# Layer-norm output of chunks 3 to 7 transposed by a DRAM bounce and VectorE 32×32 blocks in place of TensorE transposes

A Trainium2 kernel in raw Bass, reviewed for correctness before it was run.

## The reference

~~~python
import numpy as np
import jax
import jax.numpy as jnp
def _softmax(x, axis=-1):
    return jax.nn.softmax(x, axis=axis)
def _gelu(x):
    return jax.nn.gelu(x, approximate=True)
def _silu(x):
    return jax.nn.silu(x)
def _sigmoid(x):
    return jax.nn.sigmoid(x)
def _layernorm(x, axis=-1, eps=1e-05):
    m = jnp.mean(x, axis=axis, keepdims=True)
    v = jnp.var(x, axis=axis, keepdims=True)
    return (x - m) / jnp.sqrt(v + eps)
def _scatter_add(tgt, idx, src, axis=0):
    return tgt.at[idx].add(src)
def _segment_sum(src, seg, n):
    return jax.ops.segment_sum(src, seg, n)
kernel_name = 'mk_flamingo_gated_d1_seqx_r4_92af99'
def setup_inputs(seed: int=0):
    np.random.seed(seed)
    _w = jnp.asarray
    def _rec_inputs():
        import jax
        import jax.numpy as jnp
        _rk = jax.random.key(seed)
        x = -0.000125 + 0.9999 * jax.random.normal(jax.random.fold_in(_rk, 1), (4, 512, 512), jnp.float32)
        _lenS = 512 - jax.random.randint(jax.random.fold_in(_rk, 7), (4,), 0, max(1, 512 // 4) + 1, jnp.int32)
        _lenS2 = 512 - jax.random.randint(jax.random.fold_in(_rk, 8), (4,), 0, max(1, 512 // 4) + 1, jnp.int32)
        _ctx_2048P = jax.random.normal(jax.random.fold_in(_rk, 11), (4, 16, 512), jnp.float32)
        _ctx_2048c = jax.random.dirichlet(jax.random.fold_in(_rk, 511), 0.3 * jnp.ones((16,), jnp.float32), (4, 512))
        _ctx_2048t = jnp.einsum('bsk,bkd->bsd', _ctx_2048c, _ctx_2048P)
        _ctx_2048t = _ctx_2048t * jax.lax.rsqrt(jnp.mean(jnp.square(_ctx_2048t)) + 1e-12) * 0.953939
        ctx_2048 = -1.52775e-05 + 0.999936 * (_ctx_2048t + 0.3 * jax.random.normal(jax.random.fold_in(_rk, 611), (4, 512, 512), jnp.float32))
        _g = jax.random.normal(jax.random.fold_in(_rk, 9001), (2, 1), jnp.float32)
        _g = jnp.sign(_g) * jnp.maximum(jnp.abs(_g), 1.0) + (_g == 0) * 1.0
        g_xattn = _g[0]
        g_ffn = _g[1]
        return (x, ctx_2048, g_xattn, g_ffn)
    x, ctx_2048, g_xattn, g_ffn = _rec_inputs()
    def _L0_xattn_setup():
        import jax, jax.numpy as jnp
        import numpy as np
        B, S, D, H = (4, 1024, 512, 16)
        HD = D // H
        key = jax.random.key(seed)
        ks = jax.random.split(key, 12)
        sc = 1.0 / np.sqrt(D)
        inp = {'q': jax.random.normal(ks[0], (B, S, D), jnp.float32), 'k': jax.random.normal(ks[1], (B, S, D), jnp.float32), 'v': jax.random.normal(ks[2], (B, S, D), jnp.float32), 'Wq': jax.random.normal(ks[3], (D, D), jnp.float32) * sc, 'bq': jnp.zeros((D,), jnp.float32), 'Wk': jax.random.normal(ks[4], (D, D), jnp.float32) * sc, 'bk': jnp.zeros((D,), jnp.float32), 'Wv': jax.random.normal(ks[5], (D, D), jnp.float32) * sc, 'bv': jnp.zeros((D,), jnp.float32), 'Wo': jax.random.normal(ks[6], (D, D), jnp.float32) * sc, 'bo': jnp.zeros((D,), jnp.float32)}
        return inp
    _L0_xattn_all = _L0_xattn_setup()
    _L0_xattn_in = {k: v for k, v in _L0_xattn_all.items() if k in ('Wq', 'bq', 'Wk', 'bk', 'Wv', 'bv', 'Wo', 'bo')}
    del _L0_xattn_all
    def _L0_ffn_setup():
        import jax, jax.numpy as jnp
        import numpy as np
        key = jax.random.key(seed)
        k1, k2, k3, k4 = jax.random.split(key, 4)
        B, S, D_IN, D_OUT = (4, 1024, 512, 512)
        x = jax.random.normal(k1, (B, S, D_IN), dtype=jnp.float32)
        weight = jax.random.normal(k2, (D_OUT, D_IN), dtype=jnp.float32) * 0.02
        scale_weight = jax.random.uniform(k3, (D_OUT,), dtype=jnp.float32, minval=0.5, maxval=1.5)
        bias = jax.random.normal(k4, (D_OUT,), dtype=jnp.float32) * 0.02
        return {'x': x, 'weight': weight, 'scale_weight': scale_weight, 'bias': bias}
    _L0_ffn_all = _L0_ffn_setup()
    _L0_ffn_in = {k: v for k, v in _L0_ffn_all.items() if k in ('weight', 'scale_weight', 'bias')}
    del _L0_ffn_all
    return {'x': x, 'ctx_2048': ctx_2048, 'g_xattn': g_xattn, 'g_ffn': g_ffn, 'L0_xattn_Wq': _L0_xattn_in['Wq'], 'L0_xattn_bq': _L0_xattn_in['bq'], 'L0_xattn_Wk': _L0_xattn_in['Wk'], 'L0_xattn_bk': _L0_xattn_in['bk'], 'L0_xattn_Wv': _L0_xattn_in['Wv'], 'L0_xattn_bv': _L0_xattn_in['bv'], 'L0_xattn_Wo': _L0_xattn_in['Wo'], 'L0_xattn_bo': _L0_xattn_in['bo'], 'L0_ffn_weight': _L0_ffn_in['weight'], 'L0_ffn_scale_weight': _L0_ffn_in['scale_weight'], 'L0_ffn_bias': _L0_ffn_in['bias']}
def reference(x, ctx_2048, g_xattn, g_ffn, L0_xattn_Wq, L0_xattn_bq, L0_xattn_Wk, L0_xattn_bk, L0_xattn_Wv, L0_xattn_bv, L0_xattn_Wo, L0_xattn_bo, L0_ffn_weight, L0_ffn_scale_weight, L0_ffn_bias):
    import jax
    import jax.numpy as jnp
    def _L0_xattn_ref(q, k, v, Wq, bq, Wk, bk, Wv, bv, Wo, bo):
        import jax, jax.numpy as jnp
        import numpy as np
        B, S, D, H = (4, 1024, 512, 16)
        HD = D // H
        bs, sl, nf = q.shape
        Q = (q @ Wq.T + bq).reshape(bs, sl, H, HD)
        K = (k @ Wk.T + bk).reshape(bs, sl, H, HD)
        V = (v @ Wv.T + bv).reshape(bs, sl, H, HD)
        score = jnp.einsum('bshd,bsgd->bshg', Q, K)
        weight = jax.nn.softmax(score, axis=-1)
        attn = jnp.einsum('bshg,bsgd->bshd', weight, V).reshape(bs, sl, nf)
        return attn @ Wo.T + bo
    def _L0_ffn_ref(x, weight, scale_weight, bias):
        import jax, jax.numpy as jnp
        import numpy as np
        w = weight * scale_weight[:, None]
        out = jnp.einsum('bsi,oi->bso', x, w) + bias
        return out
    x = x + jnp.tanh(g_xattn[0]) * _L0_xattn_ref(_layernorm(x, axis=-1), ctx_2048, ctx_2048, L0_xattn_Wq, L0_xattn_bq, L0_xattn_Wk, L0_xattn_bk, L0_xattn_Wv, L0_xattn_bv, L0_xattn_Wo, L0_xattn_bo)
    x = x + jnp.tanh(g_ffn[0]) * _L0_ffn_ref(_layernorm(x, axis=-1), L0_ffn_weight, L0_ffn_scale_weight, L0_ffn_bias)
    return x
_drawn_inputs = setup_inputs
def setup_inputs(seed=0):
    import zlib
    import numpy as np
    out = dict(_drawn_inputs(seed))
    spreads = {'L0_xattn_bq': (0.0, 0.1),
     'L0_xattn_bk': (0.0, 0.1),
     'L0_xattn_bv': (0.0, 0.1),
     'L0_xattn_bo': (0.0, 0.1)}
    factors = {'L0_ffn_bias': 4.096}
    for name, (base, spread) in spreads.items():
        noise = np.random.default_rng([zlib.crc32(name.encode()), seed]).standard_normal(out[name].shape)
        drawn = base * np.exp(spread * noise) if base else spread * noise
        out[name] = jnp.asarray(drawn.astype(out[name].dtype))
    for name, factor in factors.items():
        out[name] = (out[name] * factor).astype(out[name].dtype)
    return out
~~~

## The kernel before

This version passed the check below.

Parts that the change does not touch are left out, as marked.

~~~python
from contextlib import ExitStack
import concourse.bass as bass
from concourse import mybir
F32 = mybir.dt.float32
F32R = mybir.dt.float32r
ALU = mybir.AluOpType
ACT = mybir.ActivationFunctionType
AXIS_X = mybir.AxisListType.X
P = 128
B, S, D = 4, 512, 512
H, HD = 16, 32
KC = D // P
QH = P // HD
TILES = 2
TOK = TILES * P
CHUNKS = B * S // TOK
PER_B = S // TOK
OCT = 8
OCTS = P // OCT
PAIRS = OCT // 2
HT = H * TILES
BANK = 512
GROUPS = QH
GT = TOK // GROUPS
ROWS = P // 2
ROW_TOK = OCT // 2
EIGHTS = GT // OCT
PAD = ROWS // HD
ACT_TOKENS = {0: 1, CHUNKS - 1: 2}
POOL_OCTS = 6
EPS = 1e-5
HI, LO = 0, 1
DMA = 16
MOVES = GROUPS * QH
V_SAVED = 4 * DMA
WARM = (12,)
def reached(engine, semaphore, value):
    if not (isinstance(value, int) and value <= 0):
        engine.wait_ge(semaphore, value)
def gated_attention_kernel(nc, x, ctx_t, g_attn, g_ffn, wq_t, bq, wk_t, bk, wv_t, bv, wo_t, bo,
                           wf_t, scale, bf, v_scratch, out):
    stack = ExitStack()
    with stack:
        def sb(name, shape, dt=F32):
            return stack.enter_context(nc.sbuf_tensor(name, shape, dt))
        def psum(name, banks=1):
            return stack.enter_context(nc.psum_tensor(name, [P, banks * BANK], F32))
        def sem(name):
            return stack.enter_context(nc.semaphore(name))
# ... lines 50 to 79 left out
        probs = sb("probs", [P, OCTS, 2, H])
        total = sb("total", [P, OCTS, 2])
        inv_total = sb("inv_total", [P, OCTS, 2])
        probs_t = sb("probs_t", [P, OCTS, HT])
        spread = sb("spread", [P, OCTS, HT, ROW_TOK])
        raw_spare = sb("raw_spare", [P, KC * D])
        late = sb("late", [P, 2, TOK * KC])
        x2_spare = sb("x2_spare", [P, TILES, D])
        wf_raw = sb("wf_raw", [P, KC, D // 2])
        attn_t = late[:, 0].rearrange("p (k n) -> p k n", k=KC)
        x2 = late[:, 1].rearrange("p (t n) -> p t n", t=TILES)
        spread_flat = spread[:].rearrange("p o h t -> p (o h t)")
        w_raw = [w.rearrange("p (k n) -> p k n", k=KC) for w in (
            spread_flat, raw_spare[:], late[:].rearrange("p a n -> p (a n)"))]
        acc = [psum(f"acc{i}") for i in range(2)]
        turn_ps = [psum(f"turn_ps{i}") for i in range(2)]
        score_ps = [psum(f"score_ps{i}") for i in range(2)]
        attn_ps = psum("attn_ps", 2)
        last_tile = ((acc[1], slice(0, D // 2)), (attn_ps, slice(D // 2, D)))
        biases_in, bv_in, consts_in = sem("biases_in"), sem("bv_in"), sem("consts_in")
        gates_in, scale_in = sem("gates_in"), sem("scale_in")
        x_in, res_in, ctx_in = sem("x_in"), sem("res_in"), sem("ctx_in")
        q_moved, k_moved, k_laid = sem("q_moved"), sem("k_moved"), sem("k_laid")
        q_saved = sem("q_saved")
        k_saved = sem("k_saved")
        v_saved, v_in = sem("v_saved"), sem("v_in")
        y_saved = [sem(f"y_saved{t}") for t in range(TILES)]
        y_spare_saved = sem("y_spare_saved")
        sp_passed, dve_passed, pe_passed = sem("sp_passed"), sem("dve_passed"), sem("pe_passed")
        zeroed, consts_made, gates_done, rows_scaled = (
            sem("zeroed"), sem("consts_made"), sem("gates_done"), sem("rows_scaled"))
        w_scaled, w_hi, w_lo = sem("w_scaled"), sem("w_hi"), sem("w_lo")
        v_mm, q_mm, k_mm, o_mm, f_mm = (sem(n) for n in ("v_mm", "q_mm", "k_mm", "o_mm", "f_mm"))
        score_mm, attn_mm, x1_turned, x2_turned = (
            sem(n) for n in ("score_mm", "attn_mm", "x1_turned", "x2_turned"))
        v_out, q_out, k_out, o_out, f_out, a_out = (
            sem(n) for n in ("v_out", "q_out", "k_out", "o_out", "f_out", "a_out"))
        x1_hi, x1_lo, x2_hi, x2_lo, ctx_hi, ctx_lo, at_hi, at_lo = (
            sem(n) for n in ("x1_hi", "x1_lo", "x2_hi", "x2_lo", "ctx_hi", "ctx_lo", "at_hi", "at_lo"))
        s_turned, s_peak, s_sub, s_exp, s_total, s_inv, s_probs, s_back = (
            sem(n) for n in ("s_turned", "s_peak", "s_sub", "s_exp", "s_total", "s_inv", "s_probs", "s_back"))
        spread_dve, spread_pool, spread_act = sem("spread_dve"), sem("spread_pool"), sem("spread_act")
        a_out_dve = sem("a_out_dve")
        n_stats = [sem(f"n{i}_stats") for i in (1, 2)]
        n_aggr = [sem(f"n{i}_aggr") for i in (1, 2)]
        n_eps = [sem(f"n{i}_eps") for i in (1, 2)]
        n_rstd = [sem(f"n{i}_rstd") for i in (1, 2)]
        n_done = [sem(f"n{i}_done") for i in (1, 2)]
        res_biased, x2_biased = sem("res_biased"), sem("x2_biased")
        q_scratch = nc.dram_tensor("q_scratch", (P, KC * TOK), F32, kind="Internal").ap()
        k_scratch = nc.dram_tensor("k_scratch", (P, KC * TOK), F32, kind="Internal").ap()
        x_rows = x.rearrange("b s d -> (b s) d")
        out_rows = out.rearrange("b s d -> (b s) d")
        def tiles_of(rows, c):
            return rows[bass.ds(c * TOK, TOK), :].rearrange("(t p) n -> p t n", p=P)
        def v_halves(c):
            return v_scratch[bass.ds(c * TOK, TOK), :].rearrange("(r n) d -> r n d", r=2)
        def by_rows(w):
            return w.rearrange("(k p) n -> p k n", p=P)
        W_ORDER = [("wk", wk_t, 0, (0, P, D // 2)), ("wv", wv_t, 2, (0, D // 2)), ("wq", wq_t, 1, (0, D // 2)),
                   ("wo", wo_t, 0, (0, D // 2)), ("wf", wf_t, 3, (0, D // 2))]
        WK, WV, WQ, WO, WF = range(len(W_ORDER))
        def piece(w, n, j):
            starts = (*W_ORDER[n][3], D)
# ... lines 144 to 158 left out
        def steps(engine, step, ahead=2):
            step(0)
            step(1)
            with engine.Fori(2, CHUNKS - ahead) as i:
                step(i)
            for i in range(CHUNKS - ahead, CHUNKS + 1):
                step(i)
        def exists(c):
            return not isinstance(c, int) or 0 <= c < CHUNKS
        def first(c):
            return isinstance(c, int) and c == 0
        def final(c):
            return isinstance(c, int) and c == CHUNKS - 1
        def late_f(c):
            return isinstance(c, int) and c == CHUNKS - 3
        def at_parts(c):
            return x2_parts if first(c) else xa_parts
        def shared_spread(c):
            return first(c) or final(c)
        def x2_of(c):
            return x2_spare if isinstance(c, int) and c == CHUNKS - 2 else x2
        def f_banks(c, t):
            if final(c) and t == TILES - 1:
                return last_tile
            if isinstance(c, int) and c >= CHUNKS - 3:
                return ((score_ps[t], slice(0, D)),)
            return ((acc[t], slice(0, D)),)
        def groups_of(c, tile, engine):
            each = GROUPS // TILES
            if not final(c):
                return range(tile * each, (tile + 1) * each) if engine == "act" else ()
            return (tile * each + (0 if engine == "act" else 1),)
        @block.sync
        def _(sp):
            def load_x(c):
                reached(sp, x1_turned, TILES * c)
                sp.sem_inc(sp_passed, 1)
                sp.dma_start(x_norm[:], tiles_of(x_rows, c)).then_inc(x_in, DMA)
            def load_res(c):
                reached(sp, o_out, TILES * c)
                sp.sem_inc(sp_passed, 1)
                sp.dma_start(x_res[:], tiles_of(x_rows, c)).then_inc(res_in, DMA)
            def load_ctx(c):
                reached(sp, ctx_lo, c)
                sp.sem_inc(sp_passed, 1)
                sp.dma_start(ctx_raw[:], ctx_t[:, bass.ds(c * TOK, TOK)].rearrange(
                    "(k p) n -> p k n", p=P)).then_inc(ctx_in, DMA)
            def save_q(c):
                sp.wait_ge(q_out, KC * (c + 1))
                reached(sp, q_moved, DMA * GROUPS * c)
                sp.sem_inc(sp_passed, 1)
# ... lines 210 to 218 left out
            def save_k(c):
                sp.wait_ge(k_out, KC * (c + 1))
                reached(sp, k_moved, DMA * GROUPS * c)
                sp.sem_inc(sp_passed, 1)
                sp.dma_start(k_scratch[:], k_t[:].rearrange("p t m n -> p (t m n)")).then_inc(k_saved, DMA)
            def load_k(c):
                sp.wait_ge(k_saved, DMA * (c + 1))
                sp.sem_inc(sp_passed, 1)
                reached(sp, k_laid, c)
                for t in range(GROUPS):
                    sp.dma_start(k_rows[HD * t:HD * (t + 1)].rearrange("p q m n -> p q (m n)"),
                                 k_scratch[:].rearrange("(q d) (t x) -> t d q x", q=QH, t=GROUPS)[t]
                                 ).then_inc(k_moved, DMA)
            def save_v(c):
                sp.wait_ge(v_out, TILES * (c + 1))
                sp.sem_inc(sp_passed, 1)
                for half in range(2):
                    for r in range(2):
                        part = 2 * half + r
                        sp.dma_start(v_halves(c)[r].rearrange("(t h n) d -> h n t d", t=TILES, h=2)[half],
                                     v_rows[HD * part:HD * (part + 1)]).then_inc(v_saved, DMA)
            def load_v(c):
                sp.wait_ge(v_saved, V_SAVED * (c + 1))
                reached(sp, attn_mm, 2 * c)
                sp.sem_inc(sp_passed, 1)
                for r in range(2):
                    sp.dma_start(v_keys[ROWS * r:ROWS * (r + 1)], v_halves(c)[r].rearrange(
                        "(o e) (g d) -> (e g) o d", e=ROW_TOK, d=HD)).then_inc(v_in, DMA)
            def save_y(c, tiles=range(TILES)):
                for t in tiles:
                    for n, (_, cols) in enumerate(f_banks(c, t)):
                        sp.wait_ge(f_out, TILES * c + t + n + 1)
                        sp.sem_inc(sp_passed, 1)
                        sp.dma_start(out_rows[bass.ds(c * TOK + P * t, P), cols], x2_of(c)[:, t, cols]
                                     ).then_inc(y_saved[t] if x2_of(c) is x2 else y_spare_saved, DMA)
            def load_w(n, j):
                _, w, slot, _ = W_ORDER[n]
# ... lines 256 to 297 left out
            def sync_step(i):
# ... lines 299 to 301 left out
                    save_y(i - 2, (0,))
                if exists(i):
                    load_res(i)
                if late_f(i - 2):
                    save_y(i - 2, (1,))
                if exists(i + 2):
                    load_ctx(i + 2)
                if exists(i + 1):
                    save_k(i + 1)
                    save_q(i + 1)
                    load_k(i + 1)
                    load_q(i + 1)
                if exists(i + 1):
                    save_v(i + 1)
                if exists(i - 1) and not late_f(i - 1):
                    save_y(i - 1)
                if exists(i + 1):
                    load_v(i + 1)
                if exists(i + 3):
                    load_x(i + 3)
            steps(sp, sync_step, ahead=3)
            sp.wait_ge(v_saved, V_SAVED * CHUNKS)
            for t in range(TILES):
                sp.wait_ge(y_saved[t], DMA * (CHUNKS - 1 + (len(last_tile) - 1 if t == TILES - 1 else 0)))
            sp.wait_ge(y_spare_saved, DMA * TILES)
        @block.tensor
        def _(pe):
            def bank_free(user, c, b):
                if user in ("v", "o", "f"):
                    pe.wait_ge({"v": v_out, "o": o_out, "f": f_out}[user], TILES * c + b + 1)
                elif user:
                    pe.wait_ge({"q": q_out, "k": k_out}[user], KC * c + 2 * (b + 1))
            def product(dst, left, right, low_ready=None, right_low_ready=None, right_low_last=False):
                mixed = ((LO, HI), (HI, LO)) if right_low_last else ((HI, LO), (LO, HI))
# ... lines 336 to 342 left out
                return last
            def rows_layer(parts, w, done, high_ready, low_ready=None, banks=lambda t: ((acc[t], slice(0, D)),),
                           tiles=range(TILES), w_low_ready=None):
                for t in tiles:
                    high_ready(t)
                    for n, (bank, cols) in enumerate(banks(t)):
                        product(bank[:, cols], lambda a, k: parts[:, a, k, P * t:P * (t + 1)],
                                lambda b, k: weights[w][:, b, k, cols],
                                (lambda: low_ready(t)) if low_ready and n == 0 else None,
                                w_low_ready if t == 0 else None, bool(w_low_ready)).then_inc(done, 1)
            def cols_layer(w, parts, done, prev, prev_c, w_new=None, low_ready=None, blocks=range(2)):
                for b in blocks:
                    bank_free(prev, prev_c, b)
                    for m in (2 * b, 2 * b + 1):
                        w_low_ready = None
                        if w_new is not None and P * m in W_ORDER[w_new][3]:
                            ready = pieces_to(w_new, W_ORDER[w_new][3].index(P * m))
                            pe.wait_ge(w_hi, ready)
                            def w_low_ready(ready=ready):
                                pe.wait_ge(w_lo, ready)
                        last = product(acc[b][:, TOK * (m % 2):TOK * (m % 2 + 1)],
                                       lambda a, k: weights[w][:, a, k, P * m:P * (m + 1)],
                                       lambda c, k: parts[:, c, k, :],
                                       w_low_ready, low_ready if m == 0 else None)
                    last.then_inc(done, 1)
            def turn(src, done, t):
                for k in range(KC):
                    last = pe.transpose(turn_ps[t][:, P * k:P * (k + 1)], src[:, t, P * k:P * (k + 1)], ident[:])
                last.then_inc(done, 1)
            def turn_x1(c, prev):
                for t in range(TILES):
                    pe.wait_ge(n_done[0], TILES * c + t + 1)
                    prev(t)
                    turn(x_norm, x1_turned, t)
            def turn_x2(c, prev, tiles=range(TILES)):
                for t in tiles:
                    pe.wait_ge(n_done[1], TILES * c + t + 1)
                    prev(t)
                    turn(x2_norm, x2_turned, t)
            def x1_read(c):
                return lambda t: pe.wait_ge(x1_lo, TILES * c + t + 1)
            def x2_read(c):
                return lambda t: pe.wait_ge(x2_lo, TILES * c + t + 1)
            def v_layer(c, prev="q", t_done=None):
                def high_ready(t):
# ... lines 388 to 392 left out
                rows_layer(ctx_parts, "wv", v_mm, high_ready,
                           w_low_ready=(lambda: pe.wait_ge(w_lo, pieces_to(WV, 1))) if first(c) else None)
            def q_layer(c, prev="k", prev_c=None, w_new=None, blocks=range(2)):
                if 0 in blocks:
                    pe.wait_ge(x1_lo, TILES * (c + 1))
                cols_layer("wq", xa_parts, q_mm, prev, c if prev_c is None else prev_c, w_new, blocks=blocks)
            def k_layer(c, prev, prev_c, blocks=range(2)):
# ... lines 400 to 448 left out
            def attend(c):
                pe.wait_ge(v_in, 2 * DMA * (c + 1))
                reached(pe, a_out, MOVES * c)
                for b, spread_done in enumerate((spread_dve, spread_pool)):
                    if shared_spread(c) and b == 0:
                        pe.wait_ge(spread_dve, c + 1)
                        pe.wait_ge(spread_act, 1 if first(c) else 2)
                    elif not shared_spread(c):
                        pe.wait_ge(spread_done, c + 1 if b == 0 else c)
                    pe.sem_inc(pe_passed, 1)
                    for eight in range(EIGHTS // 2 * b, EIGHTS // 2 * (b + 1)):
# ... lines 460 to 481 left out
            def tensor_step(i):
# ... lines 483 to 494 left out
                    v_layer(1)
                elif first(i - 1):
                    k_layer(2, "v", 1)
                    pe.wait_ge(w_lo, pieces_to(WO, 1))
                    o_layer(0, "k", 2)
                    q_layer(2, "o", 0)
                else:
                    o_layer(i - 1, "f", i - 2)
                    k_layer(i + 1, "o", i - 1)
                    q_layer(i + 1)
                attend(i)
                if exists(i - 1):
                    turn_x2(i - 1, x1_read(i + 1))
                    v_layer(i + 1)
                if exists(i - 1) and not late_f(i - 1):
                    if not exists(i - 2):
                        pe.wait_ge(w_lo, pieces_to(WF, 1))
                    f_layer(i - 1, "v", i + 1)
                if exists(i + 2):
                    turn_x1(i + 2, x2_read(i - 1) if exists(i - 1) else x1_read(i + 1))
            def last_tensor_step(i):
                late_f_tile(i - 2, 0, lambda: turn_x2(i - 2, x2_read(i - 3), (1,)))
                o_layer(i - 1, "o", i - 2)
                late_f_tile(i - 2, 1, lambda: turn_x2(i - 1, x2_read(i - 2), (0,)))
                late_f_tile(i - 1, 0, lambda: turn_x2(i - 1, x2_read(i - 2), (1,)))
                late_f_tile(i - 1, 1)
            steps(pe, tensor_step)
        @block.scalar
        def _(act):
            def high(dst, src):
                return nc.scalar.activation(dst, src, ACT.Identity)
            def turned_hi(parts, ready, done, c, free, tiles=range(TILES)):
                for t in tiles:
                    act.wait_ge(ready, TILES * c + t + 1)
                    free(t)
                    high(parts[:, HI, :, P * t:P * (t + 1)],
                         turn_ps[t][:].rearrange("p (k n) -> p k n", k=KC)).then_inc(done, 1)
            def x1_high(c):
                def free(t):
                    if exists(c - 2) and not first(c - 2):
                        act.wait_ge(o_mm, TILES * (c - 1))
                    else:
                        reached(act, q_mm, 2 * c)
                turned_hi(xa_parts, x1_turned, x1_hi, c, free)
            def x2_high(c, tiles=range(TILES)):
                def free(t):
                    reached(act, f_mm, TILES * (c - 1) + t + 1 if isinstance(c, int) and c > 0 else TILES * c)
                turned_hi(x2_parts, x2_turned, x2_hi, c, free, tiles)
            def ctx_high(c):
                act.wait_ge(ctx_in, DMA * (c + 1))
                reached(act, v_mm, 2 * c)
                high(ctx_parts[:, HI], ctx_raw[:]).then_inc(ctx_hi, 1)
            def exp(c):
                act.wait_ge(s_sub, c + 1)
                nc.scalar.activation(probs[:], probs[:], ACT.Exp).then_inc(s_exp, 1)
            def spread_some(c):
# ... lines 551 to 558 left out
                last.then_inc(spread_act, 1)
            def cols_bias(c, dst, bias, ready, taken, each, done, blocks):
                if 0 in blocks:
                    reached(act, taken, each * c)
                for m in [m for b in blocks for m in (2 * b, 2 * b + 1)]:
                    if m % 2 == 0:
                        act.wait_ge(ready, 2 * c + m // 2 + 1)
                    nc.scalar.activation(
                        dst[:, :, m, :],
                        acc[m // 2][:, TOK * (m % 2):TOK * (m % 2 + 1)].rearrange("p (t n) -> p t n", t=GROUPS),
                        ACT.Identity, bias=bias[:, m:m + 1]).then_inc(done, 1)
            def q_bias(c, blocks=range(2)):
                cols_bias(c, q_t, bq_col, q_mm, q_saved, DMA, q_out, blocks)
# ... lines 572 to 587 left out
            def attn_high(c, tile):
                if tile == 0 and not first(c):
                    act.wait_ge(q_mm, 2 * (c + 2) if exists(c + 1) else 2 * CHUNKS)
                if final(c):
                    act.wait_ge(a_out, MOVES * c + QH * (tile + 1))
                    act.wait_ge(a_out_dve, QH * (tile + 1))
                else:
                    act.wait_ge(a_out, MOVES * c + MOVES // TILES * (tile + 1))
                high(at_parts(c)[:, HI, :, P * tile:P * (tile + 1)],
                     attn_t[:, :, P * tile:P * (tile + 1)]).then_inc(at_hi, 1)
            def w_high(n, j):
# ... lines 599 to 601 left out
                else:
                    act.wait_ge(w_in[n, j], DMA)
                high(piece(weights[name][:, HI], n, j), raw_piece(n, j)).then_inc(w_hi, 1)
            ctx_high(0)
            for j in range(3):
# ... lines 607 to 625 left out
            def scalar_step(i):
# ... lines 627 to 639 left out
                if first(i):
                    q_bias(1, (1,))
                    act.wait_ge(q_out, KC * 2)
                    act.wait_ge(q_moved, DMA * GROUPS)
                    act.dma_start(q_scratch[:], q_t[:].rearrange("p t m n -> p (t m n)")).then_inc(q_saved, DMA)
# ... lines 645 to 669 left out
                x2_high(i - 1)
                attn_high(i, 0)
                lay_keys(i + 1)
                attn_copy(i, 1)
                attn_high(i, 1)
                if exists(i + 2):
                    ctx_high(i + 2)
            steps(act, scalar_step)
        @block.vector
        def _(dve):
            def low(dst, src, hi):
                return nc.vector.tensor_tensor(dst, src, hi.bitcast(F32), ALU.subtract)
            def turned_lo(parts, hi_done, done, c, tiles=range(TILES)):
                for t in tiles:
                    dve.wait_ge(hi_done, TILES * c + t + 1)
                    n = slice(P * t, P * (t + 1))
                    low(parts[:, LO, :, n], turn_ps[t][:].rearrange("p (k n) -> p k n", k=KC),
                        parts[:, HI, :, n]).then_inc(done, 1)
            def row_stats(which, src, c, t):
                if which == 0 and t == 0:
                    dve.wait_ge(x_in, DMA * (c + 1))
                if which == 1:
                    dve.wait_ge(o_out, TILES * c + t + 1)
                nc.vector.bn_stats(stats[which][:, t, :], src[:, t, :]).then_inc(n_stats[which], 1)
            def variance(which, c, tiles):
                done = TILES * c + tiles[-1] + 1
                dve.wait_ge(n_stats[which], done)
                dve.sem_inc(dve_passed, 1)
                for t in tiles:
                    nc.vector.bn_aggr(moments[which][:, t, :], stats[which][:, t, :]).then_inc(n_aggr[which], 1)
                dve.wait_ge(n_aggr[which], done)
                t = slice(tiles[0], tiles[-1] + 1)
                nc.vector.tensor_scalar(var_eps[which][:, t], moments[which][:, t, 1], EPS, None,
                                        ALU.add).then_inc(n_eps[which], len(tiles))
            def norm_stats(which, src, c, tiles=(0, 1)):
                for t in tiles:
                    row_stats(which, src, c, t)
                variance(which, c, tiles)
            def norm_apply(which, src, dst, c, tiles=(0, 1)):
                dve.wait_ge(n_rstd[which], TILES * c + tiles[-1] + 1)
                for t in tiles:
                    nc.vector.tensor_scalar(dst[:, t, :], src[:, t, :], moments[which][:, t, 0:1],
                                            rstd[which][:, t:t + 1], ALU.subtract, ALU.mult
                                            ).then_inc(n_done[which], 1)
            def second_stats(c, t):
                norm_stats(1, x2_of(c), c, (t,))
            def second_apply(c, t):
                if t == 0:
                    dve.wait_ge(v_saved, V_SAVED * (c + 2 if exists(c + 1) else CHUNKS))
                norm_apply(1, x2_of(c), x2_norm, c, (t,))
            def scale_w(j):
                dve.wait_ge(w_in[WF, j], DMA)
                raw = raw_piece(WF, j)
                nc.vector.tensor_tensor(raw, raw, scale_row[:, D // 2 * j:D // 2 * (j + 1)].unsqueeze(1)
                                        .broadcast_to([P, KC, D // 2]), ALU.mult).then_inc(w_scaled, 1)
            def w_low(n, j):
                name = W_ORDER[n][0]
                dve.wait_ge(w_hi, pieces_to(n, j))
                low(piece(weights[name][:, LO], n, j), raw_piece(n, j),
                    piece(weights[name][:, HI], n, j)).then_inc(w_lo, 1)
            def v_bias(c, t):
                dve.wait_ge(v_mm, TILES * c + t + 1)
                if exists(c - 2):
                    dve.wait_ge(x2_turned, TILES * (c - 1))
                else:
                    reached(dve, v_saved, V_SAVED * c)
                nc.vector.tensor_tensor(v_rows[:, t, :], acc[t][:], bv_row[:], ALU.add).then_inc(v_out, 1)
            def scores_turn(c):
                by_half = turned[:].rearrange("p (o r) a b g -> p r o (a b g)", r=2)
# ... lines 739 to 745 left out
            def softmax_a(c):
                dve.wait_ge(s_turned, 2 * (c + 1))
                for s in range(2):
                    nc.vector.tensor_reduce(peak[:, :, s], own(s), AXIS_X, ALU.max).then_inc(s_peak, 1)
                for s in range(2):
                    dve.wait_ge(s_peak, 2 * c + s + 1)
# ... lines 752 to 755 left out
            def softmax_b(c):
                dve.wait_ge(s_exp, c + 1)
                nc.vector.tensor_reduce(total[:], probs[:], AXIS_X, ALU.add).then_inc(s_total, 1)
                dve.wait_ge(s_total, c + 1)
                nc.vector.reciprocal(inv_total[:], total[:]).then_inc(s_inv, 1)
                dve.wait_ge(s_inv, c + 1)
                nc.vector.tensor_tensor(probs[:], probs[:], inv_total[:].unsqueeze(3).broadcast_to([P, OCTS, 2, H]),
                                        ALU.mult).then_inc(s_probs, 1)
                dve.wait_ge(s_probs, c + 1)
                nc.vector.transpose(probs_t[:].rearrange("p o c -> p (o c)"),
                                    probs[:].rearrange("p o s g -> p (o s g)")).then_inc(s_back, 1)
            def spread_first(c):
                dve.wait_ge(s_back, c + 1)
                reached(dve, attn_mm, 2 * c)
                if shared_spread(c):
                    own = ACT_TOKENS[c]
                    nc.vector.tensor_tensor(
# ... lines 773 to 775 left out
                        same_token[:, own:].unsqueeze(1).broadcast_to([P, OCTS * HT, ROW_TOK - own]),
                        ALU.mult).then_inc(spread_dve, 1)
                    return
                n = OCTS - POOL_OCTS
                nc.vector.tensor_tensor(
                    spread[:, :n].rearrange("p o h t -> p (o h) t"),
                    probs_t[:, :n].rearrange("p o h -> p (o h)").unsqueeze(2).broadcast_to([P, n * HT, ROW_TOK]),
                    same_token[:].unsqueeze(1).broadcast_to([P, n * HT, ROW_TOK]), ALU.mult).then_inc(spread_dve, 1)
            def attn_low(c, t):
                dve.wait_ge(at_hi, TILES * c + t + 1)
                n = slice(P * t, P * (t + 1))
                low(at_parts(c)[:, LO, :, n], attn_t[:, :, n], at_parts(c)[:, HI, :, n]).then_inc(at_lo, 1)
            def attn_some(c, tile):
                if tile == 0:
                    dve.wait_ge(attn_mm, 2 * (c + 1))
                    dve.wait_ge(at_lo, TILES * c)
                for t in groups_of(c, tile, "dve"):
                    for q in range(QH):
                        nc.vector.tensor_copy(attn_rows(t, q), attn_block(t, q)).then_inc(a_out_dve, 1)
            def f_residual(c, t):
                dve.wait_ge(x2_biased, TILES * c + t + 1)
                for n, (bank, cols) in enumerate(f_banks(c, t)):
                    dve.wait_ge(f_mm, TILES * c + t + n + 1)
                    nc.vector.scalar_tensor_tensor(x2_of(c)[:, t, cols], bank[:, cols], tanh_g[:, 1:2],
                                                   x2_of(c)[:, t, cols], ALU.mult, ALU.add).then_inc(f_out, 1)
            def o_residual(c, t):
                if x2_of(c) is x2:
# ... lines 803 to 805 left out
                nc.vector.scalar_tensor_tensor(x2_of(c)[:, t, :], acc[t][:], tanh_g[:, 0:1], x_res[:, t, :],
                                               ALU.mult, ALU.add).then_inc(o_out, 1)
            def ctx_low(c):
                dve.wait_ge(ctx_hi, c + 1)
                low(ctx_parts[:, LO], ctx_raw[:], ctx_parts[:, HI]).then_inc(ctx_lo, 1)
            ctx_low(0)
            for j in range(3):
# ... lines 813 to 838 left out
            def second_step():
# ... lines 840 to 844 left out
                for row, n in ((bo_row, 0), (bf_row, 1)):
                    nc.vector.tensor_scalar(row[:], row[:], tanh_g[:, n:n + 1], None, ALU.mult).then_inc(rows_scaled, 1)
                softmax_b(1)
                turned_lo(xa_parts, x1_hi, x1_lo, 2)
                attn_low(0, 1)
                spread_first(1)
                for t in range(TILES):
                    o_residual(0, t)
                    second_stats(0, t)
                for t in range(TILES):
                    second_apply(0, t)
                dve.wait_ge(scale_in, DMA)
                scale_w(0)
                scale_w(1)
                norm_stats(0, x_norm, 3)
                w_low(WF, 0)
                norm_apply(0, x_norm, x_norm, 3)
                w_low(WF, 1)
                turned_lo(x2_parts, x2_hi, x2_lo, 0)
                v_bias(2, 0)
                v_bias(2, 1)
                attn_low(1, 0)
                attn_low(1, 1)
                f_residual(0, 0)
                f_residual(0, 1)
            def vector_step(i):
                if first(i):
                    return first_step()
                if first(i - 1):
                    return second_step()
                if final(i - 1):
                    return last_step(i)
                scores_turn(i)
                softmax_a(i)
                if final(i):
                    return last_softmax_step(i)
                o_residual(i - 1, 0)
                softmax_b(i)
                o_residual(i - 1, 1)
                turned_lo(xa_parts, x1_hi, x1_lo, i + 1)
                spread_first(i)
                for t in range(TILES):
                    second_stats(i - 1, t)
                    second_apply(i - 1, t)
                if exists(i + 2):
                    norm_stats(0, x_norm, i + 2)
                    norm_apply(0, x_norm, x_norm, i + 2)
                turned_lo(x2_parts, x2_hi, x2_lo, i - 1)
                v_bias(i + 1, 0)
                v_bias(i + 1, 1)
                if not late_f(i - 1):
                    attn_low(i, 0)
                    attn_low(i, 1)
                    f_residual(i - 1, 0)
                    f_residual(i - 1, 1)
            def last_softmax_step(i):
                attn_low(i - 1, 0)
                attn_low(i - 1, 1)
                f_residual(i - 2, 0)
# ... lines 904 to 933 left out
        def _(pool):
            def root(which, c, first=0, count=TILES):
                t = slice(first, first + count)
                pool.wait_ge(n_eps[which], TILES * c + first + count)
                nc.gpsimd.tensor_tensor(rstd[which][:, t], var_eps[which][:, t], minus_half[:, t],
                                        ALU.pow).then_inc(n_rstd[which], count)
            def ctx_low(c):
                pool.wait_ge(ctx_hi, c + 1)
                nc.gpsimd.tensor_tensor(ctx_parts[:, LO], ctx_raw[:], ctx_parts[:, HI].bitcast(F32),
                                        ALU.subtract).then_inc(ctx_lo, 1)
            def res_bias(c):
                pool.wait_ge(res_in, DMA * (c + 1))
# ... lines 946 to 948 left out
            def x2_bias(c):
                for t in range(TILES):
                    pool.wait_ge(n_done[1], TILES * c + t + 1)
                    nc.gpsimd.tensor_tensor(x2_of(c)[:, t, :], x2_of(c)[:, t, :], bf_row[:], ALU.add
                                            ).then_inc(x2_biased, 1)
            def spread_last(c):
# ... lines 955 to 957 left out
                nc.gpsimd.tensor_tensor(
# ... lines 959 to 961 left out
                    same_token[:].unsqueeze(1).broadcast_to([P, POOL_OCTS * HT, ROW_TOK]),
                    ALU.mult).then_inc(spread_pool, 1)
            made = sem("made")
            nc.gpsimd.memset(ident[:], 0.0).then_inc(made, 1)
# ... lines 966 to 1001 left out
def kernel(**inputs):
# ... lines 1003 to 1022 left out
    args = [nc.dram_tensor(k, v.shape, _mybir.dt.from_np(v.dtype), kind="ExternalInput").ap()
            for k, v in arrays.items()]
    args.append(nc.dram_tensor("v_scratch", (B * S, D), _mybir.dt.float32, kind="Internal").ap())
    args.append(nc.dram_tensor("out", (B, S, D), _mybir.dt.float32, kind="ExternalOutput").ap())
# ... lines 1027 to 1030 left out
~~~

## The change

From chunk 3 on, the first layer-norm's output is no longer transposed on TensorE through `turn_ps`. VectorE writes it with the feature blocks regrouped by quadrant into `x_quads`. SP saves it to `x_scratch` and reloads it so that each 32-partition quadrant holds its own features for all tokens. One VectorE block transpose then fills `x1_t`, from which the high and low parts are split. This takes eight transposes per chunk off TensorE and leaves `turn_ps` to the second norm; both new buffers reuse the raw weight space `raw_spare`.

~~~diff
--- before.py
+++ after.py
@@ -33,8 +33,9 @@
 DMA = 16
 MOVES = GROUPS * QH
 V_SAVED = 4 * DMA
 WARM = (12,)
+FIRST_BOUNCED = 3
 def reached(engine, semaphore, value):
     if not (isinstance(value, int) and value <= 0):
         engine.wait_ge(semaphore, value)
 def gated_attention_kernel(nc, x, ctx_t, g_attn, g_ffn, wq_t, bq, wk_t, bk, wv_t, bv, wo_t, bo,
@@ -88,8 +89,10 @@
         wf_raw = sb("wf_raw", [P, KC, D // 2])
         attn_t = late[:, 0].rearrange("p (k n) -> p k n", k=KC)
         x2 = late[:, 1].rearrange("p (t n) -> p t n", t=TILES)
         spread_flat = spread[:].rearrange("p o h t -> p (o h t)")
+        x_quads = raw_spare[:, :TILES * D]
+        x1_t = raw_spare[:, TILES * D:].rearrange("p (k n) -> p k n", k=KC)
         w_raw = [w.rearrange("p (k n) -> p k n", k=KC) for w in (
             spread_flat, raw_spare[:], late[:].rearrange("p a n -> p (a n)"))]
         acc = [psum(f"acc{i}") for i in range(2)]
         turn_ps = [psum(f"turn_ps{i}") for i in range(2)]
@@ -102,8 +105,9 @@
         q_moved, k_moved, k_laid = sem("q_moved"), sem("k_moved"), sem("k_laid")
         q_saved = sem("q_saved")
         k_saved = sem("k_saved")
         v_saved, v_in = sem("v_saved"), sem("v_in")
+        x_saved, x_moved = sem("x_saved"), sem("x_moved")
         y_saved = [sem(f"y_saved{t}") for t in range(TILES)]
         y_spare_saved = sem("y_spare_saved")
         sp_passed, dve_passed, pe_passed = sem("sp_passed"), sem("dve_passed"), sem("pe_passed")
         zeroed, consts_made, gates_done, rows_scaled = (
@@ -127,8 +131,9 @@
         n_done = [sem(f"n{i}_done") for i in (1, 2)]
         res_biased, x2_biased = sem("res_biased"), sem("x2_biased")
         q_scratch = nc.dram_tensor("q_scratch", (P, KC * TOK), F32, kind="Internal").ap()
         k_scratch = nc.dram_tensor("k_scratch", (P, KC * TOK), F32, kind="Internal").ap()
+        x_scratch = nc.dram_tensor("x_scratch", (TOK, D), F32, kind="Internal").ap()
         x_rows = x.rearrange("b s d -> (b s) d")
         out_rows = out.rearrange("b s d -> (b s) d")
         def tiles_of(rows, c):
             return rows[bass.ds(c * TOK, TOK), :].rearrange("(t p) n -> p t n", p=P)
@@ -170,8 +175,14 @@
         def final(c):
             return isinstance(c, int) and c == CHUNKS - 1
         def late_f(c):
             return isinstance(c, int) and c == CHUNKS - 3
+        def by_pe(c):
+            return isinstance(c, int) and c < FIRST_BOUNCED
+        def turned_by_pe(t):
+            return turn_ps[t][:].rearrange("p (k n) -> p k n", k=KC)
+        def x1_source(c):
+            return turned_by_pe if by_pe(c) else lambda t: x1_t[:, :, P * t:P * (t + 1)]
         def at_parts(c):
             return x2_parts if first(c) else xa_parts
         def shared_spread(c):
             return first(c) or final(c)
@@ -190,9 +201,12 @@
             return (tile * each + (0 if engine == "act" else 1),)
         @block.sync
         def _(sp):
             def load_x(c):
-                reached(sp, x1_turned, TILES * c)
+                if by_pe(c - 1):
+                    reached(sp, x1_turned, TILES * c)
+                else:
+                    sp.wait_ge(n_done[0], TILES * c)
                 sp.sem_inc(sp_passed, 1)
                 sp.dma_start(x_norm[:], tiles_of(x_rows, c)).then_inc(x_in, DMA)
             def load_res(c):
                 reached(sp, o_out, TILES * c)
@@ -228,8 +242,20 @@
                 for t in range(GROUPS):
                     sp.dma_start(k_rows[HD * t:HD * (t + 1)].rearrange("p q m n -> p q (m n)"),
                                  k_scratch[:].rearrange("(q d) (t x) -> t d q x", q=QH, t=GROUPS)[t]
                                  ).then_inc(k_moved, DMA)
+            def save_x(c):
+                sp.wait_ge(n_done[0], TILES * (c + 1))
+                sp.sem_inc(sp_passed, 1)
+                sp.dma_start(x_scratch.rearrange("(t p) n -> p t n", p=P),
+                             x_quads.rearrange("p (t n) -> p t n", t=TILES)).then_inc(x_saved, DMA)
+            def load_x_quads(c):
+                sp.wait_ge(x_saved, DMA * (c + 1 - FIRST_BOUNCED))
+                sp.sem_inc(sp_passed, 1)
+                for q in range(QH):
+                    sp.dma_start(x_quads[HD * q:HD * (q + 1)].rearrange("p (a x) -> p a x", x=P),
+                                 x_scratch.rearrange("(a s) (q x) -> q s a x", s=HD, q=QH)[q]
+                                 ).then_inc(x_moved, DMA)
             def save_v(c):
                 sp.wait_ge(v_out, TILES * (c + 1))
                 sp.sem_inc(sp_passed, 1)
                 for half in range(2):
@@ -310,10 +336,14 @@
                     save_k(i + 1)
                     save_q(i + 1)
                     load_k(i + 1)
                     load_q(i + 1)
+                if exists(i + 2):
+                    save_x(i + 2)
                 if exists(i + 1):
                     save_v(i + 1)
+                if exists(i + 2):
+                    load_x_quads(i + 2)
                 if exists(i - 1) and not late_f(i - 1):
                     save_y(i - 1)
                 if exists(i + 1):
                     load_v(i + 1)
@@ -503,16 +533,16 @@
                     k_layer(i + 1, "o", i - 1)
                     q_layer(i + 1)
                 attend(i)
                 if exists(i - 1):
-                    turn_x2(i - 1, x1_read(i + 1))
+                    turn_x2(i - 1, x1_read(i + 1) if first(i - 1) else x2_read(i - 2))
                     v_layer(i + 1)
                 if exists(i - 1) and not late_f(i - 1):
                     if not exists(i - 2):
                         pe.wait_ge(w_lo, pieces_to(WF, 1))
                     f_layer(i - 1, "v", i + 1)
-                if exists(i + 2):
-                    turn_x1(i + 2, x2_read(i - 1) if exists(i - 1) else x1_read(i + 1))
+                if first(i):
+                    turn_x1(i + 2, x1_read(i + 1))
             def last_tensor_step(i):
                 late_f_tile(i - 2, 0, lambda: turn_x2(i - 2, x2_read(i - 3), (1,)))
                 o_layer(i - 1, "o", i - 2)
                 late_f_tile(i - 2, 1, lambda: turn_x2(i - 1, x2_read(i - 2), (0,)))
@@ -522,21 +552,20 @@
         @block.scalar
         def _(act):
             def high(dst, src):
                 return nc.scalar.activation(dst, src, ACT.Identity)
-            def turned_hi(parts, ready, done, c, free, tiles=range(TILES)):
+            def turned_hi(parts, ready, done, c, free, tiles=range(TILES), src=turned_by_pe):
                 for t in tiles:
                     act.wait_ge(ready, TILES * c + t + 1)
                     free(t)
-                    high(parts[:, HI, :, P * t:P * (t + 1)],
-                         turn_ps[t][:].rearrange("p (k n) -> p k n", k=KC)).then_inc(done, 1)
+                    high(parts[:, HI, :, P * t:P * (t + 1)], src(t)).then_inc(done, 1)
             def x1_high(c):
                 def free(t):
                     if exists(c - 2) and not first(c - 2):
                         act.wait_ge(o_mm, TILES * (c - 1))
                     else:
                         reached(act, q_mm, 2 * c)
-                turned_hi(xa_parts, x1_turned, x1_hi, c, free)
+                turned_hi(xa_parts, x1_turned, x1_hi, c, free, src=x1_source(c))
             def x2_high(c, tiles=range(TILES)):
                 def free(t):
                     reached(act, f_mm, TILES * (c - 1) + t + 1 if isinstance(c, int) and c > 0 else TILES * c)
                 turned_hi(x2_parts, x2_turned, x2_hi, c, free, tiles)
@@ -678,14 +707,13 @@
         @block.vector
         def _(dve):
             def low(dst, src, hi):
                 return nc.vector.tensor_tensor(dst, src, hi.bitcast(F32), ALU.subtract)
-            def turned_lo(parts, hi_done, done, c, tiles=range(TILES)):
+            def turned_lo(parts, hi_done, done, c, tiles=range(TILES), src=turned_by_pe):
                 for t in tiles:
                     dve.wait_ge(hi_done, TILES * c + t + 1)
                     n = slice(P * t, P * (t + 1))
-                    low(parts[:, LO, :, n], turn_ps[t][:].rearrange("p (k n) -> p k n", k=KC),
-                        parts[:, HI, :, n]).then_inc(done, 1)
+                    low(parts[:, LO, :, n], src(t), parts[:, HI, :, n]).then_inc(done, 1)
             def row_stats(which, src, c, t):
                 if which == 0 and t == 0:
                     dve.wait_ge(x_in, DMA * (c + 1))
                 if which == 1:
@@ -704,8 +732,22 @@
             def norm_stats(which, src, c, tiles=(0, 1)):
                 for t in tiles:
                     row_stats(which, src, c, t)
                 variance(which, c, tiles)
+            def x1_apply(c):
+                if by_pe(c):
+                    return norm_apply(0, x_norm, x_norm, c)
+                dve.wait_ge(n_rstd[0], TILES * (c + 1))
+                for t in range(TILES):
+                    nc.vector.tensor_scalar(
+                        x_quads[:, D * t:D * (t + 1)].rearrange("p (q k r) -> p k q r", q=QH, k=KC),
+                        x_norm[:, t, :].rearrange("p (k q r) -> p k q r", k=KC, q=QH), moments[0][:, t, 0:1],
+                        rstd[0][:, t:t + 1], ALU.subtract, ALU.mult).then_inc(n_done[0], 1)
+            def x1_turn(c):
+                dve.wait_ge(x_moved, DMA * QH * (c + 1 - FIRST_BOUNCED))
+                nc.vector.transpose(x1_t.rearrange("p k (a s) -> p a k s", s=HD),
+                                    x_quads.rearrange("p (a k r) -> p a k r", k=KC, r=HD)
+                                    ).then_inc(x1_turned, TILES)
             def norm_apply(which, src, dst, c, tiles=(0, 1)):
                 dve.wait_ge(n_rstd[which], TILES * c + tiles[-1] + 1)
                 for t in tiles:
                     nc.vector.tensor_scalar(dst[:, t, :], src[:, t, :], moments[which][:, t, 0:1],
@@ -857,9 +899,9 @@
                 scale_w(0)
                 scale_w(1)
                 norm_stats(0, x_norm, 3)
                 w_low(WF, 0)
-                norm_apply(0, x_norm, x_norm, 3)
+                x1_apply(3)
                 w_low(WF, 1)
                 turned_lo(x2_parts, x2_hi, x2_lo, 0)
                 v_bias(2, 0)
                 v_bias(2, 1)
@@ -877,19 +919,20 @@
                 scores_turn(i)
                 softmax_a(i)
                 if final(i):
                     return last_softmax_step(i)
+                x1_turn(i + 1)
                 o_residual(i - 1, 0)
                 softmax_b(i)
                 o_residual(i - 1, 1)
-                turned_lo(xa_parts, x1_hi, x1_lo, i + 1)
+                turned_lo(xa_parts, x1_hi, x1_lo, i + 1, src=x1_source(i + 1))
                 spread_first(i)
                 for t in range(TILES):
                     second_stats(i - 1, t)
                     second_apply(i - 1, t)
                 if exists(i + 2):
                     norm_stats(0, x_norm, i + 2)
-                    norm_apply(0, x_norm, x_norm, i + 2)
+                    x1_apply(i + 2)
                 turned_lo(x2_parts, x2_hi, x2_lo, i - 1)
                 v_bias(i + 1, 0)
                 v_bias(i + 1, 1)
                 if not late_f(i - 1):
~~~

## The check

The check is the build for the chip, then a run in the instruction-level simulator with its race detector on. The run must end, and the outputs must be finite and agree with the reference within bounds. The ways it can end:

A. it passes
B. a data race: two accesses to the same memory (SBUF, PSUM or DRAM) that nothing orders, a PSUM bank conflict among them
C. a semaphore race: a wait that different increments can meet, or an increment or clear that is not ordered with a wait and can change what the wait sees
D. deadlock or hang: instructions wait on each other for ever, whether the build finds the cycle, the simulator stops, or the run times out
E. NaN or inf turns up in an output or on the way
F. wrong values: finite, but they differ from the reference by more than the check allows
G. a read of memory that was never written or still holds another tile's data, or an access out of bounds
H. the build refuses the kernel: no space, an operand or instruction that the hardware rules do not allow, or a check of the builder such as low-precision accumulation
I. the chip stops the program with an error

## The review, before the run

**Layout.** `x1_apply` puts token 128t+p, feature 128k+32q+r at `x_quads[p, t, q, k, r]`. `save_x` keeps the token as the row of `x_scratch`. `load_x_quads` puts row 32a+s, block q on partition 32q+s at `[a, k, r]`. The block transpose swaps s and r inside quadrant q, so `x1_t[32q+r, k, 32a+s]` holds token 32a+s, feature 128k+32q+r. That is what `turn_ps[t]` held. Sizes agree: 8·4·32 = 1024, and the two halves of `raw_spare` are disjoint.

**Which chunks.** CHUNKS is 8.
- TensorE turns chunk 2 in step 0 (`if first(i): turn_x1(i + 2, ...)`).
- VectorE applies chunk 3 in `second_step` and chunks 4 to 7 in steps 2 to 5. It turns chunks 3 to 7 in steps 2 to 6; step 7 returns before `x1_turn`.
- SP saves chunks 3 to 7 in steps 1 to 5. A generic step 0 would call `save_x(2)` and spoil `x_saved` and `x_moved`. ScalarE already issues the chunk 1 save of q in its step 0, with the count that `save_q(1)` would add, so SP's step 0 must take another path in the hidden lines.

**Counts.**
- `x_saved` gains 16 per chunk against `DMA * (c + 1 - FIRST_BOUNCED)`.
- `x_moved` gains 64 against `DMA * QH * (...)`; the next four loads cannot start before that wait.
- `x1_turned` reaches 6 from TensorE, then rises by 2 per VectorE transpose. ScalarE waits for 2c+1 and 2c+2, and one increment of 2 meets both. The two incrementers are ordered: `load_x(3)` waits for 6, and `x1_turn(3)` follows from that load.

**Reuse in flight.**
- `x_quads`: the reload waits for `x_saved`. The next `x1_apply` follows `x1_turn` on VectorE, and the `x1_hi` wait between them shows that the transpose finished.
- `x_scratch`: `save_x(c+1)` waits on `n_done[0]`, which follows `x1_turn(c)`, which waited for every load of chunk c.
- `x1_t`: ScalarE's read is covered by `x1_hi`. VectorE's own read is covered by `x1_lo`, the q product and the next scores, before the next transpose.
- `x_norm`: its only readers for c ≥ 3 are on VectorE, so `sp.wait_ge(n_done[0], TILES * c)` is enough. For c ≤ 3 the old wait stays.
- `turn_ps`: in step 1 the earlier user is `turn_x1(2)`, hence `x1_read(2)`. From step 2 it is `turn_x2(i-2)`, hence `x2_read(i - 2)`. No TensorE write meets an unread bank.
- `raw_spare` earlier held raw `wq`. VectorE's `w_low` waits for `w_hi`, so ScalarE's read is over before `x1_apply(3)`.

**Deadlock.** `x1_turn(i+1)` in VectorE step i needs SP step i-1 up to `load_x_quads(i+1)`. That needs `n_done[0]` and `v_out` from VectorE step i-1, and k and q outputs from step i-1. `x1_apply` precedes `v_bias` there, matching SP's `save_x`, `save_v` order. The transpose comes before `softmax_b`, so it never waits for `exp(i)`. Scores already had to precede the q product of chunk i+1.

**Waits removed from TensorE.** The old end-of-step waits are implied where `f_layer(i - 1)` needs the low parts of x2. VectorE makes those after `x1_apply(i+2)`.

**Operands and numerics.** `tensor_scalar` and the transpose have three free dimensions, with equal shapes on both sides. fp32 block transposes are already used for `probs_t`. `low` now has two SBUF inputs, both starting at partition 0, so the skill's page "VectorE: DVE Perf Modes" gives no different-quadrant hazard. Each buffer is wholly written before it is read. Moving data exactly costs no accuracy.

**Least trusted.** The hidden `raw_piece` decides where the second half of `wf` sits. `x1_apply(3)` runs before `w_low(WF, 1)`, so placing it in `raw_spare` would corrupt it. `wf` has its own slot 3, `wf_raw` holds exactly half, and `x2_spare` is the right size and idle until chunk 6. That makes `x2_spare` and `wf_raw` the likely places for the two halves. Next is whether the builder accepts the four-dimensional transpose operand.

Chances: A 77%, B 6%, C 2%, D 4%, E 1%, F 5%, G 1%, H 4%, I 0%.

Forecast: A

## The result

The version passed the check. It also gave the right result on a Trainium2 chip.

## Which parts matter

Each of these was run through the same check:

- the change without its part at lines 232 to 514 (from `def save_v(c):`) of the kernel before: failed with a data race ("RaceCondition: Single-core race (core 0) / WRITE(x_norm) without proper synchronization with prior op READ(x_norm) which is PE instruction #709, but this WRITE is only synchronized with PE instructions through #708. The current op is SDMA packets on HWDGE queue of SP (qSPDynamicHW) engines 0,1,2,3,4,5,6,7,8,9,10,11,12,13,14,15 (#78 on engine 0). / Prior Instruction I-1236 :  PE Matmult wait:S[x2_lo]>=1 out=[dt.float32@turn_ps0_set:[[512, 128], [1, 128]]] in=[dt.float32@ident_set:[[128, 128], [1, 128]], dt.float32@x_norm_set:[[1024, 128], [1, 128]]] start")

## Why

**`x_norm` when the DMA load comes back.** For chunks 0 to 2 TensorE reads `x_norm`, and the next load waits for the transposes: `if by_pe(c - 1): reached(sp, x1_turned, TILES * c)`. From chunk 3 on, `x1_apply` reads `x_norm` and writes `x_quads`, so VectorE is the last reader. `sp.wait_ge(n_done[0], TILES * c)` is then enough.

The run with a part left out decides this point. It kept the weaker wait, left out SP's `save_x` and `load_x_quads`, and restored the old `turn_x1(i + 2, x2_read(i - 1) ...)` in every step that has a chunk i + 2.
- The reported PE read waits for `x2_lo>=1` and writes `turn_ps0`. The value 2(i-1)+t+1 equals 1 only for i = 1 and t = 0, so this is tile 0 of `turn_x1(3)`.
- The load that refills `x_norm` after chunk 3 is `load_x(4)`. It waits for `n_done[0]` to reach 8, which says nothing about TensorE's transposes of chunk 3.

The relaxed wait therefore needs the removal of the PE reader. Testing `by_pe(c)` in place of `by_pe(c - 1)` would open the same gap between `load_x(3)` and `turn_x1(2)` (not run).

**The switch of producer on `x1_turned`.** TensorE brings it to 6, one increment per tile over three chunks. VectorE then adds `TILES` per transpose.
- ScalarE's waits for chunk 3 are 7 and 8, and one step from 6 to 8 meets both. An increment of 1 would leave the wait for 8 unmet (not run).
- The two producers cannot mix, because `load_x(3)` waits for 6 and `x1_turn(3)` depends on that load.

**Which path a loop trip takes.** `by_pe` is false for any symbolic chunk. VectorE's loop starts at 2 and handles `i + 1`, so its first symbolic chunk is 3, equal to `FIRST_BOUNCED`. On TensorE the limit is `if first(i)`, which turns chunk 2 and nothing later. Raising `FIRST_BOUNCED` alone would break the agreement (not run).

**`x_quads`, `x_scratch` and `x1_t`.**
- Four loads add 64 to `x_moved`, and `x1_turn` waits for `DMA * QH * (c + 1 - FIRST_BOUNCED)`: 64 for chunk 3, 128 for chunk 4. Waiting for `DMA` per chunk would let the transpose start before all four quadrants had landed (not run).
- The loads overwrite `x_quads` only after `x_saved`, so the save has read it.
- The next `save_x` waits for `n_done[0]`, which comes after `x1_turn` of the chunk before. No load of that earlier chunk can still be reading `x_scratch`.
- The next `x1_apply` follows `turned_lo`, whose wait on `x1_hi` means that the transpose has finished and ScalarE has read `x1_t`.

**`turn_ps`.** Once `turn_x1` is gone, the previous user in step 2 and later is `turn_x2(i - 2)`, which `x2_read(i - 2)` names. In step 1 it is `turn_x1(2)`, hence `x1_read(i + 1) if first(i - 1)`.

**Layout.** The write order `(q k r)`, the reload onto partition 32q+s and the 32×32 block transpose put feature 128k+32q+r of token 32a+s at `x1_t[32q+r, k, 32a+s]`. That is the layout `turn_ps` gave. Swapping `k` and `q` in one rearrangement would permute features while the shapes still agree, since `KC` and `QH` are both 4 (not run). The right outputs confirm the mapping.

**Not settled.** The run with a part left out stopped at its first race. It says nothing of the bounce's own waits, though without the loads nothing would raise `x_moved` for `x1_turn`. SP's path in step 0 and the place of the second half of the raw `wf` weights are in lines left out. The pass implies that both are harmless but does not show how.

## On a chip

The simulator and one correct chip run leave open whether other DMA timings are also safe. For the bounce, the code's full-count waits on `x_saved` and `x_moved`, before which no later DMA on the same semaphore can start, are the reason to expect so: the Trainium skill's page "DMA: Bandwidth & Descriptors" says that DMAs on one queue are not ordered with each other and that only the full semaphore count means all data has landed.

## The review in hindsight

The forecast was right. The step that the run with a part left out tested was the `x_norm` line: "its only readers for c ≥ 3 are on VectorE, so `sp.wait_ge(n_done[0], TILES * c)` is enough. For c ≤ 3 the old wait stays." That run broke this condition, by keeping a TensorE reader for chunk 3, and raced there. The review also found the ordering of the two producers of `x1_turned` through `load_x(3)`.

One step was left unsaid. The review listed which chunks take which path, but it did not note that `by_pe` is false for every symbolic chunk. The list therefore also rests on VectorE's loop starting at 2 and `FIRST_BOUNCED` being 3. The two places it trusted least, the second half of `wf` and the transpose operand, did no harm.

## What to carry to other kernels

When a change moves a buffer's last reader to another engine, check that whoever overwrites the buffer does not stop waiting for the old reader while that reader still runs; check the wait at the first trip that uses the new path. The run without the TensorE edits and SP's bounce raced on TensorE's read of chunk 3, which `load_x(4)`, the first load under the new wait, overwrites. When several DMAs fill one buffer, check that the wait is for the sum of their full increments and that no later DMA on the same semaphore can be in flight before those increments have landed; the skill's DMA page warns that early completions of a later DMA can fill the count.
